# A change to a kernel

A Trainium2 kernel in Tile for eight cores. Each change is traced through the code before it is run; then its result is given, and at the end why.

## The inputs

From the reference program:

~~~python
kernel_name = 'mk_conv_seq_d1_conv_nchw512_3166ad'
_drawn_inputs = setup_float32
def setup_float32(seed: int = 0):
    np.random.seed(seed)
    _w = jnp.asarray
    def _rec_inputs():
        import jax
        import jax.numpy as jnp
        _gk = jax.random.key(0)
        x = 7.22e-05 + 1 * jax.random.normal(jax.random.fold_in(_gk, 1), (16, 512, 32, 32), jnp.float32)
        return x
    x = _rec_inputs()
    def _L0_conv_setup():
        import jax, jax.numpy as jnp
        import numpy as np
        import math
        C = 512
        G = 32
        EPS = 1e-05
        def _group_norm(x, gamma, beta):
            b, c, h, w = x.shape
            xg = x.reshape(b, G, c // G * h * w)
            mu = jnp.mean(xg, axis=-1, keepdims=True)
            var = jnp.var(xg, axis=-1, keepdims=True)
            xn = ((xg - mu) / jnp.sqrt(var + EPS)).reshape(b, c, h, w)
            return xn * gamma[None, :, None, None] + beta[None, :, None, None]
        key = jax.random.key(0)
        ks = jax.random.split(key, 7)
        B, H, W = (16, 32, 32)
        x = jax.random.normal(ks[0], (B, C, H, W), dtype=jnp.float32)
        gamma = jnp.ones((C,), dtype=jnp.float32)
        beta = jnp.zeros((C,), dtype=jnp.float32)
        fan = 1.0 / math.sqrt(C)
        qkv_w = jax.random.uniform(ks[1], (3 * C, C), minval=-fan, maxval=fan, dtype=jnp.float32)
        qkv_b = jax.random.uniform(ks[2], (3 * C,), minval=-fan, maxval=fan, dtype=jnp.float32)
        proj_w = jax.random.uniform(ks[3], (C, C), minval=-fan, maxval=fan, dtype=jnp.float32)
        proj_b = jax.random.uniform(ks[4], (C,), minval=-fan, maxval=fan, dtype=jnp.float32)
        return {'x': x, 'gamma': gamma, 'beta': beta, 'qkv_w': qkv_w, 'qkv_b': qkv_b, 'proj_w': proj_w, 'proj_b': proj_b}
    _L0_conv_all = _L0_conv_setup()
    _L0_conv_in = {k: v for k, v in _L0_conv_all.items() if k in ('gamma', 'beta', 'qkv_w', 'qkv_b', 'proj_w', 'proj_b', )}
    del _L0_conv_all
    return {
        "x": x,
        "L0_conv_gamma": _L0_conv_in["gamma"],
        "L0_conv_beta": _L0_conv_in["beta"],
        "L0_conv_qkv_w": _L0_conv_in["qkv_w"],
        "L0_conv_qkv_b": _L0_conv_in["qkv_b"],
        "L0_conv_proj_w": _L0_conv_in["proj_w"],
        "L0_conv_proj_b": _L0_conv_in["proj_b"],
    }
def setup_float32(seed=0):
    import zlib
    import numpy as np
    out = dict(_drawn_inputs(seed))
    spreads = {'L0_conv_gamma': (1.0, 0.6), 'L0_conv_beta': (0.0, 0.1)}
    factors = {'L0_conv_qkv_b': 3.791}
    for name, (base, spread) in spreads.items():
        noise = np.random.default_rng([zlib.crc32(name.encode()), seed]).standard_normal(out[name].shape)
        drawn = base * np.exp(spread * noise) if base else spread * noise
        out[name] = jnp.asarray(drawn.astype(out[name].dtype))
    for name, factor in factors.items():
        out[name] = (out[name] * factor).astype(out[name].dtype)
    return out
def setup_inputs():
    return {k: jnp.asarray(v).astype(jnp.bfloat16) for k, v in setup_float32(0).items()}
~~~

## The kernel

This version passes the check below.

~~~python
import math
from concourse import mybir, bass
from concourse.libnrt import PhysicalAddress, logical_to_physical_core_id, get_dma_mask_from_physical
ET = mybir.EngineType
AF = mybir.ActivationFunctionType
ALU = mybir.AluOpType
AX = mybir.AxisListType
BF = mybir.dt.bfloat16
F32 = mybir.dt.float32
I32 = mybir.dt.int32
SCALE = 1.0 / math.sqrt(512.0)
EPS = 1e-5
LOG_SUM_MAX = 30.0
def input_shard_spec():
    core = ("core_a", "core_b", "hbm")
    return {
        "x": (core, None, None, None),
        "L0_conv_proj_w": (core, None),
        "L0_conv_proj_b": (core,),
    }
def kernel(tc, ins, outs):
    nc = tc.nc
    out = outs[0]
    x = ins["x"]
    qkv_w, qkv_b = ins["L0_conv_qkv_w"], ins["L0_conv_qkv_b"]
    proj_w, proj_b = ins["L0_conv_proj_w"], ins["L0_conv_proj_b"]
    gamma, beta = ins["L0_conv_gamma"], ins["L0_conv_beta"]
    xr = x[:, :, :, :].rearrange("b (k p) h w -> b p k (h w)", p=128)
    own = out[:, :, :, :].rearrange("(r b) (k p) h w -> b k p r (h w)", p=128, b=2)
    wr = qkv_w[:, :].rearrange("(t k p) c -> t p k c", p=128, t=3)
    br = qkv_b[:].rearrange("(t k p) -> t p k", p=128, t=3)
    from contextlib import ExitStack
    with ExitStack() as es:
        sb = lambda name, bufs: es.enter_context(tc.sbuf_pool(name=name, bufs=bufs))
        const, wp, act2, act1, pp, pq, work, st = (
            sb("const", 1), sb("wp", 1), sb("act2", 2), sb("act1", 1), sb("pp", 2), sb("pq", 2),
            sb("work", 2), sb("st", 8))
        ps_s = es.enter_context(tc.psum_pool(name="ps_s", bufs=2))
        ps_m = es.enter_context(tc.psum_pool(name="ps_m", bufs=3))
        ps_t = es.enter_context(tc.psum_pool(name="ps_t", bufs=1))
        lands = [[const.tile([128, 7, 512], BF, name=f"land{h}{j}") for j in range(4)] for h in range(2)]
        land_aps = [l[:] for hl in lands for l in hl]
        every = const.tile([128, 8, 320], BF, name="every")
        group = [list(range(8))]
        xs = [const.tile([128, 4, 1024], BF, name=f"x{b}") for b in range(2)]
        wqk = wp.tile([128, 4, 2, 512], BF, name="wqk")
        wv = wp.tile([128, 4, 512], BF, name="wv")
        pw = wp.tile([64, 512], BF, name="pw")
        for k in range(3):
            nc.sync.dma_start(out=xs[0][:, k], in_=xr[0][:, k])
        for k in range(4):
            nc.sync.dma_start(out=wqk[:, k], in_=qkv_w[:, :].rearrange("(t k p) c -> k p t c", p=128, t=3)[k][:, 0:2])
        nc.sync.dma_start(out=xs[0][:, 3], in_=xr[0][:, 3])
        nc.sync.dma_start(out=wv[:], in_=wr[2])
        for k in range(0, 4, 2):
            nc.sync.dma_start(out=xs[1][:, k:k + 2], in_=xr[1][:, k:k + 2])
        cols = const.tile([128, 4, 4], BF, name="cols")
        for i, src in enumerate((gamma[:].rearrange("(k p) -> p k", p=128), beta[:].rearrange("(k p) -> p k", p=128),
                                 br[0], br[2])):
            nc.gpsimd.dma_start(out=cols[:, i], in_=src)
        nc.gpsimd.dma_start(out=pw[:], in_=proj_w[:, :])
        bprow = const.tile([1, 64], BF, name="bprow")
        nc.gpsimd.dma_start(out=bprow[:], in_=proj_b[:].rearrange("(o f) -> o f", o=1))
        ones = const.tile([128, 128], BF, name="ones")
        ident = const.tile([128, 128], BF, name="ident")
        grp = const.tile([128, 8, 16], F32, name="grp")
        mine = const.tile([128, 320], BF, name="mine")
        gmat = const.tile([128, 4, 512], BF, name="gmat")
        kq = const.tile([128, 4], F32, name="kq")
        mt = const.tile([128, 4, 512], BF, name="mt")
        crow = const.tile([128, 512], BF, name="crow")
        cvec = const.tile([128, 4], F32, name="cvec")
        warm = const.tile([128, 512], BF, name="warm")
        nc.vector.memset(warm[:], 0.0)
        nc.vector.memset(ones[:], 1.0)
        nc.vector.memset(grp[:], 1.0 / 16)
        nc.vector.memset(mine[:, 256:320], 0.0)
        nc.gpsimd.affine_select(out=grp[:], in_=grp[:], compare_op=ALU.is_ge, fill=0.0, base=0,
                                pattern=[[-16, 8], [0, 16]], channel_multiplier=1)
        nc.gpsimd.affine_select(out=grp[:], in_=grp[:], compare_op=ALU.is_ge, fill=0.0, base=15,
                                pattern=[[16, 8], [0, 16]], channel_multiplier=-1)
        nc.gpsimd.affine_select(out=ident[:], in_=ones[:], compare_op=ALU.is_equal, fill=0.0, base=0,
                                pattern=[[-1, 128]], channel_multiplier=1)
        def stats_chunk(b, k, bn, mv):
            for j in range(2):
                nc.vector.bn_stats(out=bn[:, k, j], in_=xs[b][:, k, j * 512:(j + 1) * 512])
            nc.vector.bn_aggr(out=mv[:, k], in_=bn[:, k])
        def stats_sums(b, k, acc):
            junk = work.tile([128, 1024], BF, name="junk")
            nc.scalar.activation(out=junk[:], in_=xs[b][:, k], func=AF.Copy, scale=1.0 / 1024, accum_out=acc[:, 0:1])
            nc.scalar.activation(out=junk[:], in_=xs[b][:, k], func=AF.Square, scale=1.0 / 32, accum_out=acc[:, 1:2])
        def moments(mv, ex, ks):
            nc.vector.tensor_tensor(out=ex[:, ks, 1], in0=mv[:, ks, 0], in1=mv[:, ks, 0], op=ALU.mult)
            nc.vector.tensor_copy(ex[:, ks, 0], mv[:, ks, 0])
            nc.vector.tensor_tensor(out=ex[:, ks, 1], in0=ex[:, ks, 1], in1=mv[:, ks, 1], op=ALU.add)
        groups = grp[:].rearrange("p a b -> p (a b)")
        def affine(ex, d, bv, ks):
            w = ks.stop - ks.start
            pg = ps_t.tile([128, 4, 2], F32, name="small")
            nc.tensor.matmul(pg[:, 0:w], lhsT=groups, rhs=ex[:, ks], start=True, stop=True)
            var = work.tile([128, 4], F32, name="var")[:, 0:w]
            gs = pg[:, 0:w]
            nc.scalar.activation(out=var, in_=gs[:, :, 0], func=AF.Square)
            nc.vector.tensor_tensor(out=var, in0=gs[:, :, 1], in1=var, op=ALU.subtract)
            nc.vector.tensor_scalar(out=var, in0=var, scalar1=0.0, scalar2=EPS, op0=ALU.max, op1=ALU.add)
            nc.scalar.activation(out=var, in_=var, func=AF.Ln)
            nc.scalar.activation(out=var, in_=var, func=AF.Exp, scale=-0.5)
            nc.vector.tensor_tensor(out=d[:, ks], in0=cols[:, 0, ks], in1=var, op=ALU.mult)
            nc.vector.tensor_tensor(out=bv[:, ks], in0=gs[:, :, 0], in1=d[:, ks], op=ALU.mult)
            nc.vector.tensor_tensor(out=bv[:, ks], in0=cols[:, 1, ks], in1=bv[:, ks], op=ALU.subtract)
        def normalize(b, ht, k, d, bv):
            nc.vector.tensor_scalar(out=ht[:, k], in0=xs[b][:, k], scalar1=d[:, k:k + 1], scalar2=bv[:, k:k + 1],
                                    op0=ALU.mult, op1=ALU.add)
        def evac(i, dst, src):
            if i % 2:
                nc.vector.tensor_copy(dst, src)
            else:
                nc.scalar.copy(out=dst, in_=src)
        def u_step(ht, pu, n, c2, c1):
            nc.tensor.matmul(pu, lhsT=gmat[:, c1, c2 * 128:(c2 + 1) * 128], rhs=ht[:, c1, n * 512:(n + 1) * 512],
                             start=(c1 == 0), stop=(c1 == 3))
        def u_out(u, pu, n, c2):
            dst = u[:, c2, n * 512:(n + 1) * 512]
            if c2 % 2:
                nc.vector.tensor_scalar(out=dst, in0=pu, scalar1=kq[:, c2:c2 + 1], scalar2=None, op0=ALU.add)
            else:
                nc.scalar.activation(out=dst, in_=pu, func=AF.Identity, bias=kq[:, c2:c2 + 1], scale=1.0)
        def project_u(ht, u, n, c2):
            pu = ps_m.tile([128, 512], F32, name="mm")[:]
            for c1 in range(4):
                u_step(ht, pu, n, c2, c1)
            u_out(u, pu, n, c2)
        def v_mm(ht, m):
            pv = ps_m.tile([128, 512], F32, name="mm")
            for c in range(4):
                nc.tensor.matmul(pv[:], lhsT=ht[:, c, m * 128:(m + 1) * 128], rhs=mt[:, c], start=(c == 0), stop=(c == 3))
            return pv
        def project_v(ht, v, m):
            pv = v_mm(ht, m)
            evac(m, v[:, m], pv[:])
        class Span:
            def __init__(self, ht, u, n0, w):
                self.ht, self.u, self.n0, self.w = ht, u, n0, w
                self.p = (pp if w == 512 else pq).tile([128, 8, w], BF, name=f"p{w}")
                self.q = work.tile([128, 2, w], BF, name=f"q{w}")
            def pair(self, j, between=None):
                n0, w = self.n0, self.w
                s = ps_s.tile([128, 2, 512], F32, name="s")
                for i in range(2):
                    m = 2 * j + i
                    if i and between:
                        between()
                    for c in range(4):
                        nc.tensor.matmul(s[:, i, 0:w], lhsT=self.ht[:, c, m * 128:(m + 1) * 128],
                                         rhs=self.u[:, c, n0:n0 + w], start=(c == 0), stop=(c == 3))
                nc.scalar.activation(out=self.p[:, 2 * j:2 * j + 2], in_=s[:, :, 0:w], func=AF.Exp, scale=SCALE)
                self.add(j)
            def add(self, j):
                q, p = self.q, self.p
                if j == 3 and self.w < 512:
                    return
                nc.vector.tensor_tensor(out=q[:, 1 if j else 0], in0=p[:, 2 * j], in1=p[:, 2 * j + 1], op=ALU.add)
                if j:
                    nc.vector.tensor_tensor(out=q[:, 0], in0=q[:, 0], in1=q[:, 1], op=ALU.add)
            def sums(self):
                lp = ps_t.tile([128, 512], F32, name="small")[:, 0:self.w]
                parts = [self.q[:, 0]] + ([self.p[:, 6], self.p[:, 7]] if self.w < 512 else [])
                for i, part in enumerate(parts):
                    nc.tensor.matmul(lp, lhsT=ones[:], rhs=part, start=(i == 0), stop=(i == len(parts) - 1))
                nc.scalar.activation(out=self.ln, in_=lp, func=AF.Ln)
                nc.scalar.activation(out=self.linv, in_=self.ln, func=AF.Exp, scale=-1.0)
            def total(self):
                self.ln = work.tile([128, 512], F32, name="ln")[:, 0:self.w]
                self.linv = work.tile([128, 512], F32, name="linv")[:, 0:self.w]
                self.sums()
            def largest(self, ext):
                nc.vector.tensor_reduce(out=ext, in_=self.ln[0:1], axis=AX.X, op=ALU.max, apply_absolute_value=True)
            def check(self, ext):
                self.total()
                self.largest(ext)
            def redo(self):
                ht, u, p = self.ht, self.u, self.p
                for t in range(self.w // 128):
                    n0 = self.n0 + t * 128
                    s = ps_s.tile([128, 2, 512], F32, name="s")
                    for i in range(2):
                        for c in range(4):
                            nc.tensor.matmul(s[:, i], lhsT=u[:, c, n0:n0 + 128], rhs=ht[:, c, i * 512:(i + 1) * 512],
                                             start=(c == 0), stop=(c == 3))
                    mx = work.tile([128, 1], F32, name="mx")
                    nc.vector.tensor_reduce(out=mx[:], in_=s[:], axis=AX.XY, op=ALU.max)
                    nc.vector.tensor_scalar(out=mx[:], in0=mx[:], scalar1=-SCALE, scalar2=None, op0=ALU.mult)
                    pn = work.tile([128, 1024], BF, name="junk")
                    nc.scalar.activation(out=pn[:], in_=s[:].rearrange("p a b -> p (a b)"), func=AF.Exp, scale=SCALE,
                                         bias=mx[:, 0:1])
                    for m in range(8):
                        tp = ps_t.tile([128, 128], BF, name="small")
                        nc.tensor.transpose(tp[:], pn[:, m * 128:(m + 1) * 128], ident[:])
                        nc.vector.tensor_copy(p[:, m, t * 128:(t + 1) * 128], tp[:])
                for j in range(4):
                    self.add(j)
                self.sums()
        def raise_flag(ext):
            flag = work.tile([1, 1], I32, name="flag")
            if ext.shape[-1] > 1:
                nc.vector.tensor_tensor(out=ext[:, 0:1], in0=ext[:, 0:1], in1=ext[:, 1:2], op=ALU.max)
            nc.vector.tensor_scalar(out=flag[:], in0=ext[:, 0:1], scalar1=LOG_SUM_MAX, scalar2=None, op0=ALU.is_gt)
            return flag
        def guard(flag, *spans, again=()):
            rv = nc.values_load(flag[0:1, 0:1], engines=(ET.PE, ET.Activation, ET.DVE), min_val=0, max_val=1)
            with tc.If(rv > 0):
                for span in spans:
                    span.redo()
                for span, v, ob, po in again:
                    av_mm(span, v, ob, po)
        def open_collective(n):
            return tc.collective(replica_groups=group, shared_outs=land_aps, sems=n, alternate_barrier_sems=True)
        def send(cc, sem, land, first, b, span, ob, o):
            dst = own[b, ob][:, :, span.n0:span.n0 + span.w]
            for arm in tc.SwitchCoreId([ET.Pool, ET.SP], n=256):
                base = arm.logical - arm.logical % 8
                rank = arm.logical % 8
                phys = lambda r: logical_to_physical_core_id(base + r, arm.node_id_4)
                t = PhysicalAddress.from_phys(phys(0), node_id=arm.node_id_4)
                if rank:
                    cc.remote_dma(land[:, rank - 1], o, remote_sem=sem, pid=t.pnc, routing_id=t.rid,
                                  dma_engine_mask=get_dma_mask_from_physical(arm.pa.phys, t.phys))
                else:
                    if first:
                        cc.wait_entry_barrier(synchronizes=land_aps)
                    tot = sum(get_dma_mask_from_physical(phys(r), t.phys).bit_count() for r in range(1, 8))
                    cc.wait_inc(sem, tot, acquire=[land])
                    nc.sync.dma_start(out=dst[:, 0], in_=o)
                    nc.sync.dma_start(out=dst[:, 1:8], in_=land)
        def av_mm(span, v, ob, po, ms=range(8)):
            for m in ms:
                nc.tensor.matmul(po, lhsT=v[:, m, ob * 128:(ob + 1) * 128], rhs=span.p[:, m],
                                 start=(m == 0), stop=(m == 7))
        def av_out(cc, b, span, ob, po):
            n0, w = span.n0, span.w
            t = work.tile([128, 512], F32, name="t")[:, 0:w]
            nc.vector.tensor_tensor(out=t, in0=po, in1=span.linv, op=ALU.mult)
            o = st.tile([128, 512], BF, name="o")[:, 0:w]
            nc.vector.scalar_tensor_tensor(out=o, in0=t, scalar=cvec[:, ob:ob + 1], in1=xs[b][:, ob, n0:n0 + w],
                                           op0=ALU.add, op1=ALU.add)
            if w == 512:
                k, land = n0 // 512 * 4 + ob, lands[n0 // 512][ob][:]
            else:
                k = n0 // 256 * 4 - 4 + ob
                land = lands[1][k // 2 - 2][:].rearrange("p r (a f) -> p a r f", a=2)[:, k % 2]
            send(cc, cc.sems[k], land, k == 0, b, span, ob, o)
        def attend(cc, b, span, v, ob):
            po = ps_m.tile([128, 512], F32, name="mm")[:, 0:span.w]
            av_mm(span, v, ob, po)
            av_out(cc, b, span, ob, po)
        with tc.manual_schedule(engines={ET.PE, ET.Activation, ET.DVE}):
            nc.scalar.preload_act_table_set("natural_log_exp_and_others")
            wps = ps_m.tile([128, 512], F32, name="mm")
            for _ in range(11):
                nc.tensor.matmul(wps[:], lhsT=warm[:, 0:128], rhs=warm[:], start=True, stop=True)
            mv = work.tile([128, 4, 2], F32, name="mv")
            bn = work.tile([128, 4, 2, 6], F32, name="bn")
            acc = work.tile([128, 2], F32, name="acc")
            ex = work.tile([128, 4, 2], F32, name="ex")
            d = work.tile([128, 4], F32, name="d")
            bv = work.tile([128, 4], F32, name="bv")
            stats_sums(0, 0, acc)
            stats_chunk(0, 1, bn, mv)
            nc.vector.tensor_copy(ex[:, 0], acc[:])
            stats_chunk(0, 2, bn, mv)
            moments(mv, ex, slice(1, 3))
            gps = [ps_s.tile([128, 2, 512], F32, name="s") for _ in range(2)]
            def gram(o):
                for c in range(4):
                    nc.tensor.matmul(gps[c // 2][:, c % 2], lhsT=wqk[:, o, 0, c * 128:(c + 1) * 128], rhs=wqk[:, o, 1],
                                     start=(o == 0), stop=(o == 3))
            gram(0)
            gram(1)
            affine(ex, d, bv, slice(0, 3))
            gram(2)
            gram(3)
            h0 = act2.tile([128, 4, 1024], BF, name="h")
            for c in range(4):
                nc.scalar.copy(out=gmat[:, c], in_=gps[c // 2][:, c % 2])
                if c < 3:
                    normalize(0, h0, c, d, bv)
            stats_chunk(0, 3, bn, mv)
            moments(mv, ex, slice(3, 4))
            u0 = act1.tile([128, 4, 1024], BF, name="u")
            wide = []
            pus = [ps_m.tile([128, 512], F32, name="mm")[:] for _ in range(3)]
            for c1 in range(4):
                if c1 == 3:
                    kqp = ps_t.tile([128, 4], F32, name="small")
                    for c in range(4):
                        for o in range(4):
                            nc.tensor.matmul(kqp[:, c:c + 1], lhsT=wqk[:, o, 1, c * 128:(c + 1) * 128],
                                             rhs=cols[:, 2, o:o + 1], start=(o == 0), stop=(o == 3))
                    nc.vector.tensor_copy(kq[:], kqp[:])
                for k in range(7):
                    if (c1, k) == (1, 4):
                        affine(ex, d, bv, slice(3, 4))
                        normalize(0, h0, 3, d, bv)
                    if k == len(pus):
                        wide.append(ps_s.tile([128, 2, 512], F32, name="s"))
                        pus += [wide[-1][:, 0], wide[-1][:, 1]]
                    u_step(h0, pus[k], k // 4, k % 4, c1)
            for k in range(7):
                u_out(u0, pus[k], k // 4, k % 4)
            project_u(h0, u0, 1, 3)
            pwT = wp.tile([128, 4, 64], BF, name="pwT")
            tps = ps_t.tile([128, 4, 64], BF, name="small")
            for k in range(4):
                nc.tensor.transpose(tps[:, k], pw[:, k * 128:(k + 1) * 128], ident[:64, :64])
            nc.vector.tensor_copy(pwT[:], tps[:])
            mv = work.tile([128, 4, 2], F32, name="mv")
            bn = work.tile([128, 4, 2, 6], F32, name="bn")
            ext = work.tile([1, 2], F32, name="ext")
            a0 = Span(h0, u0, 0, 512)
            a0.pair(0)
            stats_chunk(1, 0, bn, mv)
            mps = ps_m.tile([128, 4, 64], F32, name="mm")
            for c in range(4):
                for o in range(4):
                    nc.tensor.matmul(mps[:, c], lhsT=wv[:, o, c * 128:(c + 1) * 128], rhs=pwT[:, o],
                                     start=(o == 0), stop=(o == 3))
            rps = ps_t.tile([1, 64], F32, name="small")
            for o in range(4):
                nc.tensor.matmul(rps[:], lhsT=cols[:, 3, o:o + 1], rhs=pwT[:, o], start=(o == 0), stop=(o == 3))
            nc.vector.tensor_copy(mine[:, 0:256], mps[:].rearrange("p a b -> p (a b)"))
            nc.vector.tensor_tensor(out=mine[0:1, 256:320], in0=rps[:], in1=bprow[:], op=ALU.add)
            with tc.collective(replica_groups=group, shared_outs=[every[:]], sems=1, alternate_barrier_sems=True) as cc:
                inc = cc.remote_dma_broadcast_einops(every[:], mine[:], remote_sem=cc.sems[0], repeat="R p f -> S p R f")
                cc.wait_inc(cc.sems[0], inc, acquire=[every[:]])
            stats_chunk(1, 1, bn, mv)
            a0.pair(1)
            stats_chunk(1, 2, bn, mv)
            a0.pair(2)
            stats_chunk(1, 3, bn, mv)
            a0.pair(3)
            ex = work.tile([128, 4, 2], F32, name="ex")
            moments(mv, ex, slice(0, 4))
            d = work.tile([128, 4], F32, name="d")
            bv = work.tile([128, 4], F32, name="bv")
            h1 = act2.tile([128, 4, 1024], BF, name="h")
            a1 = Span(h0, u0, 512, 512)
            a1.pair(0)
            a1.pair(1, lambda: affine(ex, d, bv, slice(0, 4)))
            for k in range(4):
                nc.vector.tensor_copy(mt[:, k].rearrange("p (r f) -> p r f", r=8), every[:, :, k * 64:(k + 1) * 64])
            normalize(1, h1, 0, d, bv)
            normalize(1, h1, 1, d, bv)
            a1.pair(2)
            a0.check(ext[:, 0:1])
            normalize(1, h1, 2, d, bv)
            a1.pair(3)
            nc.vector.tensor_copy(crow[:].rearrange("p (r f) -> p r f", r=8), every[:, :, 256:320])
            v0 = act1.tile([128, 8, 512], BF, name="v")
            for m in range(3):
                project_v(h0, v0, m)
            normalize(1, h1, 3, d, bv)
            a1.check(ext[:, 1:2])
            flag = raise_flag(ext)
            for m in range(3, 5):
                project_v(h0, v0, m)
            cps = ps_t.tile([128, 4], F32, name="small")
            for k in range(4):
                nc.tensor.matmul(cps[:, k:k + 1], lhsT=crow[:, k * 128:(k + 1) * 128], rhs=ones[:, 0:1], start=True,
                                 stop=True)
            nc.vector.tensor_copy(cvec[:], cps[:])
            for m in range(5, 7):
                project_v(h0, v0, m)
            pv = v_mm(h0, 7)
            guard(flag, a0, a1)
            evac(7, v0[:, 7], pv[:])
            u1 = act1.tile([128, 4, 1024], BF, name="u")
            with open_collective(8) as cc:
                for n in range(2):
                    for c2 in range(4):
                        project_u(h1, u1, n, c2)
                        if c2 % 2:
                            attend(cc, 0, a0, v0, 2 * n + c2 // 2)
                b0 = Span(h1, u1, 0, 512)
                for j in range(4):
                    attend(cc, 0, a1, v0, j)
                    b0.pair(j)
            v1 = act1.tile([128, 8, 512], BF, name="v")
            ext = work.tile([1, 2], F32, name="ext")
            for m in range(3):
                project_v(h1, v1, m)
            b0.check(ext[:, 0:1])
            flag = raise_flag(ext[:, 0:1])
            for m in range(3, 7):
                project_v(h1, v1, m)
            pv = v_mm(h1, 7)
            guard(flag, b0)
            evac(7, v1[:, 7], pv[:])
            with open_collective(12) as cc:
                b1, b2 = Span(h1, u1, 512, 256), Span(h1, u1, 768, 256)
                ext = work.tile([1, 2], F32, name="ext")
                attend(cc, 1, b0, v1, 0)
                attend(cc, 1, b0, v1, 1)
                b1.pair(0)
                b1.pair(1)
                attend(cc, 1, b0, v1, 2)
                b1.pair(2)
                b1.pair(3)
                po = ps_m.tile([128, 512], F32, name="mm")
                av_mm(b0, v1, 3, po[:], range(4))
                b1.check(ext[:, 0:1])
                flag = raise_flag(ext[:, 0:1])
                av_mm(b0, v1, 3, po[:], range(4, 8))
                av_out(cc, 1, b0, 3, po[:])
                po = ps_m.tile([128, 512], F32, name="mm")[:, 0:256]
                av_mm(b1, v1, 0, po)
                guard(flag, b1, again=[(b1, v1, 0, po)])
                av_out(cc, 1, b1, 0, po)
                b2.pair(0)
                b2.pair(1)
                attend(cc, 1, b1, v1, 1)
                b2.pair(2)
                b2.pair(3)
                attend(cc, 1, b1, v1, 2)
                po = ps_m.tile([128, 512], F32, name="mm")[:, 0:256]
                b2.check(ext[:, 1:2])
                flag = raise_flag(ext[:, 1:2])
                av_mm(b1, v1, 3, po)
                av_out(cc, 1, b1, 3, po)
                po = ps_m.tile([128, 512], F32, name="mm")[:, 0:256]
                av_mm(b2, v1, 0, po)
                guard(flag, b2, again=[(b2, v1, 0, po)])
                av_out(cc, 1, b2, 0, po)
                for ob in range(1, 4):
                    attend(cc, 1, b2, v1, ob)
~~~

## The check

Each version is built for the chip and then run in the instruction-level simulator with its race detector on. The run must end, and the outputs must be finite and agree with the reference within bounds. A version can fail by a data race, a semaphore race, a deadlock, NaN or inf, wrong values, a read of memory that it has not written, or a refusal by the build. The simulator fills memory that was never written with NaN and refuses most reads of bytes that still belong to an earlier tile. Tile gives a tile its slot at its first write; tiles of one tag take their slots in the order in which the code first writes them, while other ready work may be reordered; a deadlock over slots is found when the kernel is built. The race detector takes semaphore waits and drains, with what follows from them, as order. Queue order serves between TensorE's matmuls and transposes, except in the row-tile case below; on another engine it does not order a compute instruction's write after an earlier compute instruction's read, whatever the distance. It also counts as data races, when nothing orders them, two engines on one PSUM bank and 32-partition quadrant, reads included; two matmuls from different row tiles of one tiling mode into one bank and quadrant; and two Pool instructions in which different Q7 cores both read or both write the same 16 partitions, the cores being counted from each operand's start partition. A wait on an engine's compute instruction covers its earlier compute instructions. Most reads of SBUF or PSUM bytes last written under another tensor's name are refused, padding included.

## Change 1, to the kernel above

~~~diff
--- before.py
+++ after.py
@@ -46,18 +46,22 @@
         wqk = wp.tile([128, 4, 2, 512], BF, name="wqk")
         wv = wp.tile([128, 4, 512], BF, name="wv")
         pw = wp.tile([64, 512], BF, name="pw")
-        for k in range(3):
+        cols = const.tile([128, 4, 4], BF, name="cols")
+        wqkr = qkv_w[:, :].rearrange("(t k p) c -> k p t c", p=128, t=3)
+        for k in range(2):
             nc.sync.dma_start(out=xs[0][:, k], in_=xr[0][:, k])
-        for k in range(4):
-            nc.sync.dma_start(out=wqk[:, k], in_=qkv_w[:, :].rearrange("(t k p) c -> k p t c", p=128, t=3)[k][:, 0:2])
-        nc.sync.dma_start(out=xs[0][:, 3], in_=xr[0][:, 3])
+        nc.sync.dma_start(out=cols[:, 0], in_=gamma[:].rearrange("(k p) -> p k", p=128))
+        nc.sync.dma_start(out=wqk[:, 0], in_=wqkr[0][:, 0:2])
+        nc.sync.dma_start(out=cols[:, 1], in_=beta[:].rearrange("(k p) -> p k", p=128))
+        for k in range(1, 4):
+            nc.sync.dma_start(out=wqk[:, k], in_=wqkr[k][:, 0:2])
+        for k in range(2, 4):
+            nc.sync.dma_start(out=xs[0][:, k], in_=xr[0][:, k])
         nc.sync.dma_start(out=wv[:], in_=wr[2])
         for k in range(0, 4, 2):
             nc.sync.dma_start(out=xs[1][:, k:k + 2], in_=xr[1][:, k:k + 2])
-        cols = const.tile([128, 4, 4], BF, name="cols")
-        for i, src in enumerate((gamma[:].rearrange("(k p) -> p k", p=128), beta[:].rearrange("(k p) -> p k", p=128),
-                                 br[0], br[2])):
-            nc.gpsimd.dma_start(out=cols[:, i], in_=src)
+        for i in range(2):
+            nc.gpsimd.dma_start(out=cols[:, 2 + i], in_=br[2 * i])
         nc.gpsimd.dma_start(out=pw[:], in_=proj_w[:, :])
         bprow = const.tile([1, 64], BF, name="bprow")
         nc.gpsimd.dma_start(out=bprow[:], in_=proj_b[:].rearrange("(o f) -> o f", o=1))
@@ -81,26 +85,28 @@
                                 pattern=[[16, 8], [0, 16]], channel_multiplier=-1)
         nc.gpsimd.affine_select(out=ident[:], in_=ones[:], compare_op=ALU.is_equal, fill=0.0, base=0,
                                 pattern=[[-1, 128]], channel_multiplier=1)
-        def stats_chunk(b, k, bn, mv):
-            for j in range(2):
+        def stats_chunk(b, k, bn, mv, halves=2):
+            for j in range(halves):
                 nc.vector.bn_stats(out=bn[:, k, j], in_=xs[b][:, k, j * 512:(j + 1) * 512])
-            nc.vector.bn_aggr(out=mv[:, k], in_=bn[:, k])
-        def stats_sums(b, k, acc):
-            junk = work.tile([128, 1024], BF, name="junk")
-            nc.scalar.activation(out=junk[:], in_=xs[b][:, k], func=AF.Copy, scale=1.0 / 1024, accum_out=acc[:, 0:1])
-            nc.scalar.activation(out=junk[:], in_=xs[b][:, k], func=AF.Square, scale=1.0 / 32, accum_out=acc[:, 1:2])
+            nc.vector.bn_aggr(out=mv[:, k], in_=bn[:, k, 0:halves])
+        def stats_sums(b, k, lo, acc):
+            junk = work.tile([128, 1024], BF, name="junk")[:, lo:1024]
+            src = xs[b][:, k, lo:1024]
+            nc.scalar.activation(out=junk, in_=src, func=AF.Copy, scale=1.0 / 1024, accum_out=acc[:, 0:1])
+            nc.scalar.activation(out=junk, in_=src, func=AF.Square, scale=1.0 / 32, accum_out=acc[:, 1:2])
         def moments(mv, ex, ks):
             nc.vector.tensor_tensor(out=ex[:, ks, 1], in0=mv[:, ks, 0], in1=mv[:, ks, 0], op=ALU.mult)
             nc.vector.tensor_copy(ex[:, ks, 0], mv[:, ks, 0])
             nc.vector.tensor_tensor(out=ex[:, ks, 1], in0=ex[:, ks, 1], in1=mv[:, ks, 1], op=ALU.add)
         groups = grp[:].rearrange("p a b -> p (a b)")
-        def affine(ex, d, bv, ks):
+        def group_means(ex, ks):
             w = ks.stop - ks.start
-            pg = ps_t.tile([128, 4, 2], F32, name="small")
-            nc.tensor.matmul(pg[:, 0:w], lhsT=groups, rhs=ex[:, ks], start=True, stop=True)
+            pg = ps_t.tile([128, 4, 2], F32, name="small")[:, 0:w]
+            nc.tensor.matmul(pg, lhsT=groups, rhs=ex[:, ks], start=True, stop=True)
             var = work.tile([128, 4], F32, name="var")[:, 0:w]
-            gs = pg[:, 0:w]
-            nc.scalar.activation(out=var, in_=gs[:, :, 0], func=AF.Square)
+            nc.scalar.activation(out=var, in_=pg[:, :, 0], func=AF.Square)
+            return pg, var
+        def affine(gs, var, d, bv, ks):
             nc.vector.tensor_tensor(out=var, in0=gs[:, :, 1], in1=var, op=ALU.subtract)
             nc.vector.tensor_scalar(out=var, in0=var, scalar1=0.0, scalar2=EPS, op0=ALU.max, op1=ALU.add)
             nc.scalar.activation(out=var, in_=var, func=AF.Ln)
@@ -260,46 +266,56 @@
                 nc.tensor.matmul(wps[:], lhsT=warm[:, 0:128], rhs=warm[:], start=True, stop=True)
             mv = work.tile([128, 4, 2], F32, name="mv")
             bn = work.tile([128, 4, 2, 6], F32, name="bn")
-            acc = work.tile([128, 2], F32, name="acc")
+            acc = work.tile([128, 2, 2], F32, name="acc")
             ex = work.tile([128, 4, 2], F32, name="ex")
             d = work.tile([128, 4], F32, name="d")
             bv = work.tile([128, 4], F32, name="bv")
-            stats_sums(0, 0, acc)
-            stats_chunk(0, 1, bn, mv)
-            nc.vector.tensor_copy(ex[:, 0], acc[:])
-            stats_chunk(0, 2, bn, mv)
-            moments(mv, ex, slice(1, 3))
             gps = [ps_s.tile([128, 2, 512], F32, name="s") for _ in range(2)]
+            h0 = act2.tile([128, 4, 1024], BF, name="h")
             def gram(o):
                 for c in range(4):
                     nc.tensor.matmul(gps[c // 2][:, c % 2], lhsT=wqk[:, o, 0, c * 128:(c + 1) * 128], rhs=wqk[:, o, 1],
                                      start=(o == 0), stop=(o == 3))
+            def gram_out(c):
+                nc.scalar.copy(out=gmat[:, c], in_=gps[c // 2][:, c % 2])
+            stats_sums(0, 0, 0, acc[:, 0])
+            stats_chunk(0, 1, bn, mv)
+            nc.vector.tensor_copy(ex[:, 0], acc[:, 0])
+            moments(mv, ex, slice(1, 2))
             gram(0)
-            gram(1)
-            affine(ex, d, bv, slice(0, 3))
-            gram(2)
-            gram(3)
-            h0 = act2.tile([128, 4, 1024], BF, name="h")
+            affine(*group_means(ex, slice(0, 2)), d, bv, slice(0, 2))
+            for o in range(1, 4):
+                gram(o)
+            kqp = ps_t.tile([128, 4], F32, name="small")
             for c in range(4):
-                nc.scalar.copy(out=gmat[:, c], in_=gps[c // 2][:, c % 2])
-                if c < 3:
-                    normalize(0, h0, c, d, bv)
-            stats_chunk(0, 3, bn, mv)
-            moments(mv, ex, slice(3, 4))
+                for o in range(4):
+                    nc.tensor.matmul(kqp[:, c:c + 1], lhsT=wqk[:, o, 1, c * 128:(c + 1) * 128], rhs=cols[:, 2, o:o + 1],
+                                     start=(o == 0), stop=(o == 3))
+            for c in range(2):
+                gram_out(c)
+                normalize(0, h0, c, d, bv)
+            nc.vector.tensor_copy(kq[:], kqp[:])
+            stats_chunk(0, 2, bn, mv)
+            stats_sums(0, 3, 512, acc[:, 1])
+            moments(mv, ex, slice(2, 3))
+            stats_chunk(0, 3, bn, mv, 1)
             u0 = act1.tile([128, 4, 1024], BF, name="u")
             wide = []
             pus = [ps_m.tile([128, 512], F32, name="mm")[:] for _ in range(3)]
             for c1 in range(4):
-                if c1 == 3:
-                    kqp = ps_t.tile([128, 4], F32, name="small")
-                    for c in range(4):
-                        for o in range(4):
-                            nc.tensor.matmul(kqp[:, c:c + 1], lhsT=wqk[:, o, 1, c * 128:(c + 1) * 128],
-                                             rhs=cols[:, 2, o:o + 1], start=(o == 0), stop=(o == 3))
-                    nc.vector.tensor_copy(kq[:], kqp[:])
                 for k in range(7):
+                    if (c1, k) == (0, 6):
+                        means = group_means(ex, slice(2, 3))
+                        gram_out(2)
+                        affine(*means, d, bv, slice(2, 3))
+                        moments(mv, ex, slice(3, 4))
+                        nc.vector.scalar_tensor_tensor(out=ex[:, 3], in0=ex[:, 3], scalar=0.5, in1=acc[:, 1], op0=ALU.mult,
+                                                       op1=ALU.add)
+                        normalize(0, h0, 2, d, bv)
                     if (c1, k) == (1, 4):
-                        affine(ex, d, bv, slice(3, 4))
+                        means = group_means(ex, slice(3, 4))
+                        gram_out(3)
+                        affine(*means, d, bv, slice(3, 4))
                         normalize(0, h0, 3, d, bv)
                     if k == len(pus):
                         wide.append(ps_s.tile([128, 2, 512], F32, name="s"))
@@ -345,7 +361,7 @@
             h1 = act2.tile([128, 4, 1024], BF, name="h")
             a1 = Span(h0, u0, 512, 512)
             a1.pair(0)
-            a1.pair(1, lambda: affine(ex, d, bv, slice(0, 4)))
+            a1.pair(1, lambda: affine(*group_means(ex, slice(0, 4)), d, bv, slice(0, 4)))
             for k in range(4):
                 nc.vector.tensor_copy(mt[:, k].rearrange("p (r f) -> p r f", r=8), every[:, :, k * 64:(k + 1) * 64])
             normalize(1, h1, 0, d, bv)
~~~

### Trace

1. Hunks in order.
 - Loads: `cols` is now allocated before the loads. `cols[:, 0]` and `cols[:, 1]` move to `nc.sync`, rows 2 and 3 stay on `nc.gpsimd`, and chunks 2 and 3 of `xs[0]` now load after `wqk`.
 - Helpers: `stats_chunk` gains `halves`. `stats_sums` gains `lo`. `affine` splits into `group_means` (PE matmul into tag "small" plus an ACT Square) and the rest.
 - Opening: `acc` becomes [128, 2, 2]. `gram_out` copies one quarter of `gps` (pool `ps_s`, tag "s") into `gmat`. `kqp` moves before the u loop. `gram_out(2)` and `gram_out(3)` move inside the u loop, at (0, 6) and (1, 4).
 - Last hunk: `a1.pair(1, ...)` calls the split form.

2. Loads. Are all bytes of `cols` written before they are read? Row 0 comes from gamma and row 1 from beta. The gpsimd loop has i=0 writing row 2 from `br[0]` and i=1 writing row 3 from `br[2]`, through `cols[:, 2 + i]` and `br[2 * i]`. All four rows match the old order of gamma, beta, br[0], br[2]. `wqkr[k][:, 0:2]` is the old expression under a name. k=0, then 1..3, covers `wqk`; k=0,1, then 2,3, covers `xs[0]`. Tile tracks the tile accesses, so the readers wait. These loads are complete.

3. Statistics for chunk 3. Does the split give the full moments? `stats_sums(0, 3, 512, acc[:, 1])` sums columns 512..1023 with scale 1/1024, which is half the mean of the second half. Square with scale 1/32 gives the sum of x²/1024, which is half its second moment. `stats_chunk(0, 3, bn, mv, 1)` takes j=0, columns 0..511, and aggregates `bn[:, k, 0:1]`, which was written. `moments` forms (mean, E[x²]) of that half, and the `scalar_tensor_tensor` computes 0.5·ex + acc. Shapes are [128, 2] on each side, all in SBUF. The values are right.

4. Chunks 0 to 2. `ex[:, 0]` is copied from `acc[:, 0]`, `moments` for slice(1, 2) fills row 1, and `group_means(ex, slice(0, 2))` reads rows 0 and 1. Row 2 is filled by `moments(mv, ex, slice(2, 3))` before the u loop reads it. `affine` writes d and bv for exactly its `ks`, and `normalize` reads column k afterwards. No unwritten byte appears here.

5. Tag "small", pool `ps_t`, bufs=1. The first `pg` is last read by the multiply with and scaling of `gs[:, :, 0]` in `affine`, which is written before `kqp`. `kqp` is last read by `nc.vector.tensor_copy(kq[:], kqp[:])`, which is written before the loop. The `pg` at (0, 6) is last read inside that branch, before the `pg` at (1, 4). Each slot handover has its last reader earlier in code than the next first write, so this tag advances.

6. Tag "s", pool `ps_s`, bufs=2. A tile is 2 × 512 × 4 = 4096 bytes, two banks. `gps` is two such tiles, first written by `gram(0)`, so both slots are occupied: gps[0] holds c=0,1 and gps[1] holds c=2,3, by `gps[c // 2][:, c % 2]`. Who frees them? gps[0] is last read by `gram_out(1)`, in `for c in range(2)` before the loop. gps[1] is last read by `gram_out(3)`, now at `(c1, k) == (1, 4)`.

7. Loop by hand at c1=0. `pus` starts with 3 entries from `ps_m`; tag "mm" has 3 slots, and `wps` has no reader, so its slot frees after the warm-up matmuls.
 - k=0, 1, 2: `u_step` into the three "mm" tiles with `gmat[:, 0]`, which was written.
 - k=3: 3 == len(pus), so wide[0] is allocated and pus has 5 entries. `u_step` writes wide[0] into the slot gps[0] left after `gram_out(0)` and `gram_out(1)`. This proceeds.
 - k=4: the second half of wide[0].
 - k=5: 5 == len(pus), so wide[1] is allocated and pus has 7 entries. `u_step(h0, pus[5], 1, 1, 0)` is its first write, and a slot is needed now. wide[0] stays live until `u_out` after the loop. The other slot belongs to gps[1].

8. Can gps[1] be released before that write? It needs both `gram_out(2)` and `gram_out(3)` to finish. Both are written later: `gram_out(2)` in the branch at (0, 6), `gram_out(3)` at (1, 4). The section stands under `tc.manual_schedule(engines={ET.PE, ET.Activation, ET.DVE})`, so the three engines keep the written order. On ACT, `gram_out(2)` follows the Square in `group_means(ex, slice(2, 3))`, which reads `pg`, written by a PE matmul issued after the k=5 `u_step`. PE is held at k=5, so that matmul does not issue, the Square does not run, and neither copy runs. `gram_out(3)` lies still further on, behind a second `group_means` matmul. The cycle is: PE `u_step` k=5 → slot of gps[1] → `gram_out(3)` on ACT → Square of `pg` → PE matmul after k=5.

9. Might release of only half of a tile help? wide[1] takes a whole slot, and even `gram_out(2)` by itself comes after k=5. Might the rotation choose another slot? Only two exist, and wide[0] is unread until `u_out`. In the kernel before the change, all four `gmat` copies stood ahead of the loop, so this wait had its release behind it; the changed lines remove that.

10. Remaining places. `a1.pair(1, ...)` evaluates the same matmul, Square and affine chain in the same sequence. `junk` sliced to `[:, lo:1024]` is write-only scratch in `stats_sums`. `kq` is written before `u_out` reads it. Nothing further fails.

11. Weighing. The arithmetic, loads and "small" rotation hold. The "s" rotation makes the first write of wide[1] wait for a copy that stands behind it in the fixed order, on every schedule that keeps written order. The forecast is that slot allocation finds the deadlock when the kernel is built.

Verdict before the run: it deadlocks (chance of passing: 4 in 100).

### Result

The version deadlocked.

~~~text
concourse.bass_interp.DeadlockException: Deadlock detected!
Tile s_281 (needed by I-282, InstMatmult from kernel.py::126) is waiting for a slot of tag 's' (without tag= or offset=, a tile's tag is its name) of pool 'ps_s' (bufs=2); all of that tag's slots are held by s_199, s_278.
If the tiles on a line above must be live at the same time, raise bufs= for their tag or give some of them another tag.
Core 0, ins I-284, InstMatmult from kernel.py::105 deadlocked waiting for instruction I-282, InstMatmult from kernel.py::126 to start in instruction I-284
Core 0, ins I-286, InstActivation from kernel.py::107 deadlocked waiting for instruction I-284, InstMatmult from kernel.py::105 to complete in instruction I-286
Core 0, ins I-287, InstTensorCopy from kernel.py::280 deadlocked waiting for instruction I-286, InstActivation from kernel.py::107 to start in instruction I-287
Core 0, ins I-288, InstTensorTensor from kernel.py::110 deadlocked waiting for instruction I-284, InstMatmult from kernel.py::105 to complete in instruction I-288
Core 0, ins I-288, InstTensorTensor from kernel.py::110 deadlocked waiting for instruction I-286, InstActivation from kernel.py::107 to complete in instruction I-288
Core 0, ins I-289, InstTensorScalarPtr from kernel.py::111 deadlocked waiting for instruction I-288, InstTensorTensor from kernel.py::110 to complete in instruction I-289
Core 0, ins I-290, InstActivation from kernel.py::112 deadlocked waiting for instruction I-289, InstTensorScalarPtr from kernel.py::111 to complete in instruction I-290
Core 0, ins I-290, InstActivation from kernel.py::112 deadlocked waiting for instruction I-287, InstTensorCopy from kernel.py::280 to start in instruction I-290
Core 0, ins I-291, InstActivation from kernel.py::113 deadlocked waiting for instruction I-290, InstActivation from kernel.py::112 to complete in instruction I-291
Core 0, ins I-292, InstTensorTensor from kernel.py::114 deadlocked waiting for 
~~~

## Trying a fix

Step 8 found it: s_281 is wide[1], I-282 its first u_step, s_199 likely gps[1], s_278 likely wide[0]. I-284 and I-286 are the group_means matmul and Square; I-287 is likely gram_out(2). Both copies must precede the loop; the message is cut.

~~~diff
--- before.py
+++ after.py
@@ -297,4 +297,6 @@
             nc.vector.tensor_copy(kq[:], kqp[:])
             stats_chunk(0, 2, bn, mv)
+            for c in range(2, 4):
+                gram_out(c)
             stats_sums(0, 3, 512, acc[:, 1])
             moments(mv, ex, slice(2, 3))
@@ -307,5 +309,4 @@
                     if (c1, k) == (0, 6):
                         means = group_means(ex, slice(2, 3))
-                        gram_out(2)
                         affine(*means, d, bv, slice(2, 3))
                         moments(mv, ex, slice(3, 4))
@@ -315,5 +316,4 @@
                     if (c1, k) == (1, 4):
                         means = group_means(ex, slice(3, 4))
-                        gram_out(3)
                         affine(*means, d, bv, slice(3, 4))
                         normalize(0, h0, 3, d, bv)
~~~

Both copies out of gps[1] now wait only for gram matmuls written before them, so its slot passes to wide[1] at k=5. No tile or slot is added, and gmat quarters 2 and 3 are written before their use at c1=2 and c1=3. The remaining risk is a fault in the split statistics or in the one-half bn_aggr that the deadlock hid; the code shows none. Chance of passing: 90 in 100.

The patched version passed the check.

The run confirms that the patch cures the deadlock, and that the split statistics and one-half `bn_aggr` pass with it; it was not run on a chip. "Both copies must precede the loop" is too strict: before `wide[1]`'s first write would do, even inside the loop. "wait only for gram matmuls" omits earlier ACT work. Given up are the delayed copies, now ahead of `stats_sums(0, 3, 512, acc[:, 1])`.

## Why change 1 failed

Tile hands over a slot only after the last access to its old tile, here a read, and under `tc.manual_schedule` PE, ACT and DVE keep the written order, so that reader must not depend on work behind the waiting write when no other slot of the tag can come free. The rule comes from the code and the message. Before the change, four `gmat` copies ahead of the u loop protected these lines. The build stops while instructions are being ordered, so nothing reaches a chip.

The trace in hindsight. Steps 6 to 8 decided it, and they hold. The message confirms the chain as far as the copy that is likely `gram_out(2)`; the place of `gram_out(3)` behind it comes from the code. The result bears out step 9's answer about rotation, since all slots of the tag are held. The failing version never ran, so it tests nothing in steps 2 to 4; the patched version ran with the same loads, moments and "small" rotation and passed.

To carry over. When a change delays the evacuation of a PSUM tile inside a manually ordered section, list the tag's first writes in code order and check that the last reader of every slot to be reused does not wait, in any way, on the write that needs the slot or on work behind it. Placing that reader ahead of the write, with all that it waits on, is the simple way to ensure this.
